# A change to a kernel

A Trainium2 kernel in raw Bass. Each change is traced through the code before it is run; then its result is given, and at the end why.

## The inputs

The reference program's inputs, by name, type and shape:

~~~text
L0_attn_x: float32 [8, 256, 128]
L0_attn_wq: float32 [128, 128]
L0_attn_wk: float32 [128, 128]
L0_attn_wv: float32 [128, 128]
L0_attn_wgq: float32 [128, 64]
L0_attn_wgk: float32 [128, 64]
L0_attn_wgv: float32 [128, 64]
L0_attn_r_out_w: float32 [64, 128]
L0_attn_gate_local_w: float32 [16, 8]
L0_attn_gate_remote_w: float32 [16, 8]
L0_attn_w_out: float32 [128, 128]
L0_ffn_Wg: float32 [128, 8]
L0_ffn_bg: float32 [8]
L0_ffn_W1: float32 [8, 128, 512]
L0_ffn_b1: float32 [8, 512]
L0_ffn_W2: float32 [8, 512, 128]
L0_ffn_b2: float32 [8, 128]
L0_c: float32 [8, 128]
L0_wmod: float32 [128, 768]
L1_attn_Wq: float32 [128, 128]
L1_attn_Wk: float32 [128, 128]
L1_attn_Wv: float32 [128, 128]
L1_attn_Wo: float32 [128, 128]
L1_ffn_w_gate: float32 [352, 128]
L1_ffn_w_up: float32 [352, 128]
L1_ffn_w_down: float32 [128, 352]
L1_c: float32 [8, 128]
L1_wmod: float32 [128, 768]
~~~

## The kernel

This version passes the check below. Parts that the changes do not touch are left out, as marked.

~~~python
from contextlib import ExitStack
import concourse.bass as bass
from concourse import mybir
ALU = mybir.AluOpType
ACT = mybir.ActivationFunctionType
BF16 = mybir.dt.bfloat16
F32 = mybir.dt.float32
I32 = mybir.dt.int32
F32R = mybir.dt.float32r
AX = mybir.AxisListType.X
P = 128
C = 128
B = 8
T = 2
# ... lines 15 to 18 left out
E = 8
HC = 4
FH = 352
FCH = [(0, 128), (128, 128), (256, 96)]
NEG = -1e30
PAD = 64
K_ID = 0
# ... lines 26 to 34 left out
K_END = K_TRI + 64
MODT = [(0, 0), (0, 1), (0, 3), (0, 4), (1, 0), (1, 1)]
def wait(eng, sem, value):
    if isinstance(value, int) and value <= 0:
        return
    eng.wait_ge(sem, value)
# ... lines 41 to 43 left out
    def __init__(self, eng, sem, start=0):
        self.eng, self.sem, self.n, self.it, self.per = eng, sem, start, None, 0
# ... lines 46 to 57 left out
def has(b, lo, hi):
    return not isinstance(b, int) or lo <= b < hi
# ... lines 60 to 67 left out
        for par in range(2):
# ... lines 69 to 78 left out
        last = nc.vector.bn_stats(stats[:, t, :], m["x"][:, t, :])
# ... lines 80 to 83 left out
        last = nc.vector.bn_aggr(mv[:, t, :], stats[:, t, :])
    last.then_inc(m["s_first_mv"], 1)
def first_rstd(nc, pool, m, i):
# ... lines 87 to 92 left out
    nc.gpsimd.tensor_tensor(rstd[:], veps[:, 0:T], m["mhalf"][:, 0:T], ALU.pow).then_inc(m["s_first_pool"], 1)
# ... lines 94 to 100 left out
def setup(nc, io, m, loads):
    with ExitStack() as ctx:
        def sb(name, shape, dt=F32):
            return ctx.enter_context(nc.sbuf_tensor(name, shape, dt))
        def sem(name):
            return ctx.enter_context(nc.semaphore(name))
        c_sb = sb("c_sb", [B, 2, C])
        c_exp = sb("c_exp", [B, 2, C])
        c_sig = sb("c_sig", [B, 2, C])
# ... lines 110 to 127 stand in the diff
        @block.sync
        def _(sp):
            sp.dma_start(c_sb[:, 0, :], io["L0_c"]).then_inc(s_c, 16)
            sp.dma_start(c_sb[:, 1, :], io["L1_c"]).then_inc(s_c, 16)
            sp.dma_start(con[:], io["constants"]).then_inc(s_con, 16)
            sp.dma_start(wmod[0][:], io["L0_wmod"]).then_inc(s_wm, 16)
            sp.dma_start(wmod[1][:], io["L1_wmod"]).then_inc(s_wm, 16)
            sp.dma_start(m["x"][:], io["L0_attn_x"].rearrange("b (t p) f -> p (b t) f", p=P)).then_inc(loads["x"], 16)
# ... lines 136 to 153 stand in the diff
            act.dma_start(gcol[:, 0:1], io["L0_attn_gate_local_w"].rearrange("h (d a) -> (h d) a", a=1)).then_inc(s_wq, 16)
            act.dma_start(gcol[:, 1:2], io["L0_attn_gate_remote_w"].rearrange("h (d a) -> (h d) a", a=1)).then_inc(s_wq, 16)
            act.wait_ge(s_c, 32)
            nc.scalar.activation(c_exp[:], c_sb[:], ACT.Exp, scale=-1.0).then_inc(s_exp, 1)
            act.dma_start(m["wgq"][:], io["L0_attn_wgq"]).then_inc(s_w0, 16)
            act.dma_start(m["wgk"][:], io["L0_attn_wgk"]).then_inc(s_w0, 16)
            act.dma_start(m["wgv"][:], io["L0_attn_wgv"]).then_inc(s_w0, 16)
            act.dma_start(m["rout"][:], io["L0_attn_r_out_w"]).then_inc(s_w0, 16)
            act.dma_start(m["wo0"][:], io["L0_attn_w_out"]).then_inc(s_w0, 16)
# ... lines 163 to 169 stand in the diff
            act.wait_ge(s_w0, 16 * 7)
        @block.gpsimd
        def _(pool):
            link = Chain(pool, s_pool)
            nc.gpsimd.memset(m["hT"][:], 0.0)
            nc.gpsimd.memset(m["mhalf"][:], -0.5)
# ... lines 176 to 182 stand in the diff
                    last = nc.gpsimd.memset(m["GV"][k][64 * r:64 * r + 64, :, 9 * r + 8:9 * r + 9], 1.0)
                link(last)
            first_rstd(nc, pool, m, 0)
        @block.vector
        def _(dve):
            link = Chain(dve, s_chain)
            dve.wait_ge(s_exp, 1)
            link(nc.vector.tensor_scalar_add(c_sig[:], c_exp[:], 1.0))
            link(nc.vector.reciprocal(c_exp[:], c_sig[:]))
            nc.vector.tensor_tensor(c_silu[:], c_sb[:], c_exp[:], ALU.mult).then_inc(s_dve, 1)
            dve.wait_ge(s_pe, 1)
            nc.vector.tensor_copy(cT[:], ps[4][:, 0:2 * B].rearrange("p (l b) -> p l b", l=2)).then_inc(s_dve, 1)
            dve.wait_ge(s_wq, 16 * 3)
            dve.wait_ge(s_con, 16)
            for i in range(2):
                nc.vector.tensor_scalar(G[:, i, :], con[:, K_H:K_H + H], gcol[:, i:i + 1], None, ALU.mult)
            dve.wait_ge(s_pe, 2)
            nc.vector.tensor_copy(wqT0[:], ps[7][:, 0:128]).then_inc(s_dve, 1)
# ... lines 201 to 204 left out
            dve.wait_ge(s_pe, 3)
# ... lines 206 to 214 left out
            nc.vector.tensor_scalar_add(mod8[:, 1, 4 * C:5 * C], mod8[:, 1, 4 * C:5 * C], 1.0).then_inc(s_dve, 1)
            dve.wait_ge(loads["x"], 16)
            first_stats(nc, dve, m, 0)
            dve.wait_ge(s_pe, 4)
            for i, j in MODT:
# ... lines 220 to 232 stand in the diff
            pe.wait_ge(s_con, 16)
            pe.wait_ge(s_dve, 1)
            for i in range(2):
                last = nc.tensor.transpose(ps[4][:, B * i:B * i + B], c_silu[:, i, :], con[0:B, 0:B])
            last.then_inc(s_pe, 1)
            pe.wait_ge(s_wq, 16 * 3)
            nc.tensor.transpose(ps[7][:, 0:128], m["wq0"][:], ident).then_inc(s_pe, 1)
            pe.wait_ge(s_dve, 2)
            pe.wait_ge(s_wm, 32)
            for i in range(2):
                for j in range(2):
                    last = nc.tensor.matmul(ps[2 * i + j][0:B, 0:384], cT[:, i, :], wmod[i][:, 384 * j:384 * j + 384],
                                            start=True, stop=True)
            last.then_inc(s_pe, 1)
            for i, j in MODT:
                last = nc.tensor.matmul(ps[5][:, 48 * i + B * j:48 * i + B * j + B], wmod[i][:, C * j:C * j + C], cT[:, i, :],
                                        start=True, stop=True)
# ... lines 250 to 260 stand in the diff
    J = P // W
    KW = 2 * W
# ... lines 263 to 267 left out
    JOBS = ([(0, "V1", 0), (0, "T", 1), (1, "K", 1), (1, "RT", -1), (2, "Q0", 1), (2, "R", -1), (3, "Q1", 1), (3, "GA", 1),
# ... lines 269 to 272 left out
    with ExitStack() as ctx:
        def sb(name, shape, dt=F32):
            return ctx.enter_context(nc.sbuf_tensor(f"a{layer}_{name}", shape, dt))
        def pb(name):
            return ctx.enter_context(nc.psum_tensor(f"a{layer}_{name}", [P, 512], F32))
        def sem(name):
            return ctx.enter_context(nc.semaphore(f"a{layer}_{name}"))
# ... lines 280 to 311 left out
        hT, GV, con, identb, modT, x = (m[k] for k in ["hT", "GV", "con", "identb", "modT", "x"])
# ... lines 313 to 316 left out
        ident = con[:, K_ID:K_ID + 128]
        bankS = [pb("S0"), pb("S1")]
        bankT = [pb("T0"), pb("T1")]
# ... lines 320 to 322 left out
        filled = {name: sem(f"{name}_filled") for name in NAMES}
        read = {name: sem(f"{name}_read") for name in NAMES}
        s_scores, s_shift, s_prob, s_tr, s_pT, s_pv, s_oev = [sem(n) for n in [
            "scores_ready", "shifted", "probs_ready", "probs_transposed", "pT_ready", "pv_done", "O_read"]]
        NOE = NU if L0 else T
        s_mv, s_rstd, s_xn, s_pool4, s_rem, s_comb, s_x, s_loc, s_h2, s_coef = [sem(n) for n in [
# ... lines 329 to 335 stand in the diff
            away = (k - lag) // NU
            return NU * b + (k - lag), b + away, (k - lag) % NU, away
        def kind(u):
            return u % NT == 1, (u % NT) // 2
        @block.gpsimd
        def _(pool):
# ... lines 342 to 349 left out
                link(nc.gpsimd.tensor_tensor(rstd[:], veps[:], m["mhalf"][:, 0:T], ALU.pow))
# ... lines 351 to 407 left out
        def _(dve):
# ... lines 409 to 449 left out
            def read_o(n, b, u):
# ... lines 451 to 462 left out
                if lat:
# ... lines 464 to 466 left out
                    nc.vector.tensor_tensor(rem[:, t, :].rearrange("p (h d) -> p h d", d=HD), o[:, :, 0:8],
                                            recl[:].unsqueeze(2).to_broadcast([P, LATH, HD]), ALU.mult).then_inc(s_oev, 1)
# ... lines 469 to 489 left out
            def scale_remote(b):
# ... lines 491 to 493 left out
                nc.vector.tensor_tensor(remote[:].rearrange("p t (h d) -> p t h d", d=HD),
                                        bank_of["R"][:, 0:256].rearrange("p (t h d) -> p t h d", t=T, d=HD),
                                        coef[:, 1].unsqueeze(3).to_broadcast([P, T, H, HD]), ALU.mult).then_inc(read["R"], 1)
            def gate_y(b):
                dve.wait_ge(filled["Y"], b + 1)
                wait(dve, s_x, b)
                nc.vector.tensor_tensor(yg[:], bank_of["Y"][:, 0:256].rearrange("p (t c) -> p t c", t=T),
# ... lines 501 to 507 stand in the diff
                if has(ub, 0, B):
                    softmax_shift(n, u, (NU * par + u) % 4)
                if L0 and k == 3 and has(b - 1, 0, B):
                    scale_remote(b - 1)
                n3, ub3, u3, _ = near(b, k, 3)
# ... lines 513 to 518 left out
                    read_o(n3, ub3, u3)
                if k == 2 and has(b - 1, 0, B):
# ... lines 521 to 526 stand in the diff
            def prologue():
                stats_of(1)
            run(dve, NU, slot, prologue, [link])
        @block.scalar
        def _(act):
# ... lines 532 to 569 left out
            def slot(b, k, par):
# ... lines 571 to 574 left out
                n1, ub1, u1, _ = near(b, k, 1)
# ... lines 576 to 579 left out
                if has(b, 0, B):
                    n, _, u, _ = near(b, k, 0)
# ... lines 582 to 591 left out
        def _(pe):
            def bank_free(b, i):
                if not isinstance(b, int):
                    q = (i - 2) % len(JOBS)
                    _, name, db = JOBS[q]
                    pe.wait_ge(read[name], b + db + (1 if q < i else 0))
                    return
                for q in range(i % 2, len(JOBS), 2):
                    _, name, db = JOBS[q]
# ... lines 601 to 639 left out
                        last = nc.tensor.matmul(bank[:, 256 + 32 * t:288 + 32 * t], hT[:, PAD + P * t:PAD + P * t + P], m["WG"][:],
                                                start=True, stop=True)
# ... lines 642 to 696 left out
            def values(n, b, u, par):
# ... lines 698 to 716 left out
                        out, rhs = bankO[t][:, 18 * h:18 * h + 18], V[par][:, 2 * t:2 * t + 2, h, :]
                    last = nc.tensor.matmul(out, lhsT, rhs, start=True, stop=True)
# ... lines 719 to 724 stand in the diff
                nn, ubn, un, awayn = near(b, k, -1)
                if has(ubn, 0, B):
                    scores(nn, ubn, un, (par + awayn) % 2)
                n2, ub2, u2, away2 = near(b, k, 2)
                for step in range(2):
                    for i, name, jb in todo[step:step + 1]:
# ... lines 731 to 736 left out
def build(nc, io, out):
    with ExitStack() as ctx:
        def sb(name, shape, dt=F32):
            return ctx.enter_context(nc.sbuf_tensor(name, shape, dt))
        m = {
            "con": sb("con", [P, K_END]), "identb": sb("identb", [P, P], BF16), "maskb": sb("maskb", [P, K_Q0 - K_LOC0], BF16),
            "x": sb("x", [P, B * T, C]), "modT": sb("modT", [P, 2, 6, B]),
            "gates0": sb("gates0", [P, B, 2 * C]), "rows1": sb("rows1", [P, B, 4 * C]),
            "wq0": sb("wq0", [P, C]), "wk0": sb("wk0", [P, C]), "wv0": sb("wv0", [P, C]), "wo0": sb("wo0", [P, C]),
# ... lines 746 to 758 stand in the diff
        for name in ["s_first_stats", "s_first_mv", "s_first_pool", "s_first_rstd"]:
            m[name] = ctx.enter_context(nc.semaphore(name))
# ... lines 761 to 767 stand in the diff
        attention(nc, m, 1)
        quant_ffn(nc, m, loads, out)
PRODUCTS = [(0, 1), (1, 0), (0, 0)]
def experts(nc, io, m, loads):
    with ExitStack() as ctx:
        def sb(name, shape, dt=F32):
            return ctx.enter_context(nc.sbuf_tensor(f"e_{name}", shape, dt))
        def pb(name):
            return ctx.enter_context(nc.psum_tensor(f"e_{name}", [P, 512], F32))
        def sem(name):
            return ctx.enter_context(nc.semaphore(f"e_{name}"))
        stats, mv, veps, rstd = sb("stats", [P, T, 6]), sb("mv", [P, T, 2]), sb("veps", [P, T]), sb("rstd", [P, T])
        xn = sb("xn", [P, T, C])
        hTe = [sb(f"hT{k}", [P, T * P]) for k in range(2)]
# ... lines 782 to 789 left out
        top, lg, ex, tot = sb("top", [P, T]), sb("lg", [P, T, E]), sb("ex", [P, T, E]), sb("tot", [P, T])
# ... lines 791 to 793 left out
        bankF = pb("F")
        x, con, modT = m["x"], m["con"], m["modT"]
        ident = con[:, K_ID:K_ID + 128]
        s_hid, s_gelu, s_y, s_acc, s_ff, s_fe, s_mv, s_rstd, s_xn, s_lg, s_ex, s_sel, s_x, s_dch, s_pch = [sem(n) for n in [
            "hidden_ready", "gelu_done", "y_ready", "accumulated", "front_filled", "front_read", "stats_ready", "rstd_ready",
            "xn_ready", "logits_ready", "exp_ready", "weights_ready", "x_updated", "dve_chain", "pool_chain"]]
        s_hTs, s_w1h, s_w1s = [sem(n) for n in ["features_split", "w1_high", "w1_split"]]
        NF = 4
        fronts = [(1, "T"), (2, "G"), (5, "ST"), (6, "B2")]
        job = {name: i for i, (_, name) in enumerate(fronts)}
        block = ctx.enter_context(nc.Block())
        @block.sync
        def _(sp):
            for i, n in enumerate(["w_gate", "w_up"]):
                sp.dma_start(m["wraw1"][:, i, 0:2, :], io["L1_ffn_" + n][0:256, :].rearrange("(k p) f -> p k f", p=P)).then_inc(loads["q"], 16)
                sp.dma_start(m["wraw1"][0:96, i, 2, :], io["L1_ffn_" + n][256:FH, :]).then_inc(loads["q"], 16)
            sp.dma_start(m["wraw2"][:], io["L1_ffn_w_down"]).then_inc(loads["q"], 16)
        @block.gpsimd
        def _(pool):
            link = Chain(pool, s_pch)
            link.per_pair = 4
            def rstd_of(b):
                pool.wait_ge(s_mv, b)
                settle(pool)
                link(nc.gpsimd.tensor_scalar_add(veps[:], mv[:, :, 1], 1e-5))
                nc.gpsimd.tensor_tensor(rstd[:], veps[:], m["mhalf"][:, 0:T], ALU.pow).then_inc(s_rstd, 1)
            def update(b, par):
                pool.wait_ge(s_acc, E * (b + 1))
                wait(pool, s_x, b)
                link(nc.gpsimd.tensor_tensor(yg[:], acc[par][:], m["gates0"][:, b, C:2 * C].unsqueeze(1).to_broadcast([P, T, C]),
                                             ALU.mult))
                xt = x[:, bass.ds(T * b, T), :]
                nc.gpsimd.tensor_tensor(xt, xt, yg[:], ALU.add).then_inc(s_x, 1)
            def slot(b, k, par):
                if k == 0 and has(b, 1, B + 1):
                    update(b - 1, 1 - par)
                if k == 7 and has(b, -1, B - 2):
                    rstd_of(b + 2)
# ... lines 832 to 844 stand in the diff
                for t in range(T):
                    last = nc.vector.bn_stats(stats[:, t, :], x[:, T * b + t, :])
# ... lines 847 to 851 left out
            def normalise(b):
                dve.wait_ge(s_rstd, b)
                wait(dve, s_ff, NF * (b - 1) + 1)
                for t in range(T):
                    last = nc.vector.tensor_scalar(xn[:, t, :], x[:, T * b + t, :], mv[:, t, 0:1], rstd[:, t:t + 1],
                                                   ALU.subtract, ALU.mult)
# ... lines 858 to 866 stand in the diff
                link(nc.vector.reciprocal(tot[:], tot[:]))
                link(nc.vector.tensor_tensor(prb[:], ex[:], tot[:].unsqueeze(2).to_broadcast([P, T, E]), ALU.mult))
                other = prb[:].unsqueeze(2).to_broadcast([P, T, E, E])
                own = prb[:].unsqueeze(3).to_broadcast([P, T, E, E])
# ... lines 871 to 881 left out
                nc.vector.tensor_tensor(sel[par][:], prb[:], tot[:].unsqueeze(2).to_broadcast([P, T, E]), ALU.mult).then_inc(s_sel, 1)
            def accumulate(n, b, e, par):
                dve.wait_ge(s_y, n + 1)
                if e == 0:
                    dve.wait_ge(s_fe, NF * (b + 1))
# ... lines 887 to 893 left out
            def split_features(b, par):
                dve.wait_ge(s_fe, NF * b + 1)
                wait(dve, s_hid, HC * E * (b - 1))
                link(nc.vector.tensor_copy(hTs[par][0][:], hTe[par][:]))
                nc.vector.tensor_tensor(hTs[par][1][:], hTe[par][:], hTs[par][0][:].bitcast(F32), ALU.subtract).then_inc(s_hTs, 1)
            def split_weights(e):
                dve.wait_ge(s_w1h, e + 1)
                nc.vector.tensor_tensor(w1s[1][:, e], m["w1"][:, e], w1s[0][:, e].bitcast(F32), ALU.subtract).then_inc(s_w1s, 1)
            def slot(b, k, par):
# ... lines 903 to 917 left out
                if isinstance(b, int) and b == B - 2:
                    if k == 0:
                        dve.wait_ge(loads["q"], 16 * 5)
                    m["qw1"].step(k, 0, chain_w1, m["wraw1"][:].rearrange("p a k (g j) -> p (a k g) j", j=16))
                    m["qw2"].step(k, 0, chain_w2, m["wraw2"][:].rearrange("p (g j) -> p g j", j=16))
                if isinstance(b, int) and b == B - 1 and k == 0:
                    m["qw1"].rescale(dve, nc.vector, 0, m["wq"][:])
                    m["qw2"].rescale(dve, nc.vector, 0, m["wdq"][:])
                if isinstance(b, int) and b == B - 1 and k == 2:
# ... lines 927 to 932 stand in the diff
                logits(0)
                select(0, 0)
                stats_of(1)
            run(dve, E, slot, prologue, [link], 0, 1)
        @block.scalar
        def _(act):
            def feed_h(b, par):
                act.wait_ge(s_ff, NF * b + 1)
                nc.scalar.activation(hTe[par][:], bankF[:, 0:T * P], ACT.Identity,
                                     bias=modT[:, 0, 3, bass.ds(b, 1)], scale=modT[:, 0, 4, bass.ds(b, 1)]).then_inc(s_fe, 1)
            def gelu(n, e, par):
                wait(act, s_y, n - 1)
                for c in range(HC):
                    act.wait_ge(s_hid, HC * n + c + 1)
                    nc.scalar.activation(hid[e % 2][:, c, :], bankH[c][:, 0:T * P], ACT.Gelu_apprx_tanh,
                                         bias=m["b1T"][:, HC * e + c:HC * e + c + 1]).then_inc(s_gelu, 1)
            def high_weights(e):
                nc.scalar.copy(w1s[0][:, e], m["w1"][:, e]).then_inc(s_w1h, 1)
            def fronts_of(b, k, par):
                if k == 1:
                    feed_h(b, par)
                if k == 3:
                    act.wait_ge(s_fe, NF * b + job["G"] + 1)
                    wait(act, s_sel, b)
                    nc.scalar.activation(ex[:], lg[:], ACT.Exp).then_inc(s_ex, 1)
                if k == 5:
                    act.wait_ge(s_ff, NF * b + job["ST"] + 1)
                    nc.scalar.copy(selT[:], bankF[0:E, 0:T * P]).then_inc(s_fe, 1)
                if k == 6:
                    act.wait_ge(s_ff, NF * b + job["B2"] + 1)
                    wait(act, s_acc, E * (b - 1) + 1)
                    nc.scalar.copy(b2s[:], bankF[:, 0:T * C].rearrange("p (t c) -> p t c", t=T)).then_inc(s_fe, 1)
            def slot(b, k, par):
                e, nb = (k + 1) % E, b + (k + 1) // E
                if isinstance(b, int) and b == 0 and k < E - 3:
# ... lines 968 to 973 stand in the diff
                    first_norm(nc, act, m, 2)
            def prologue():
                act.wait_ge(loads["ffn"], 16 * 5)
                for e in range(2):
                    high_weights(e)
                for k in (1, 3):
# ... lines 980 to 987 stand in the diff
            def front(b, par, name):
                i = job[name]
                wait(pe, s_fe, NF * b + i)
                if name == "T":
                    first = isinstance(b, int) and b == 0
                    if not first:
                        pe.wait_ge(s_xn, b)
                    for t in range(T):
# ... lines 996 to 1004 stand in the diff
                    for t in range(T):
                        last = nc.tensor.transpose(bankF[0:E, P * t:P * t + P], sel[par][:, t, :], ident)
                else:
                    for t in range(T):
                        last = nc.tensor.matmul(bankF[:, C * t:C * t + C], selT[:, P * t:P * t + P], m["b2"][:], start=True, stop=True)
                last.then_inc(s_ff, 1)
            def hidden(n, e, par):
                for c in range(HC):
                    wait(pe, s_gelu, HC * (n - 1) + c + 1)
# ... lines 1014 to 1017 left out
            def output(n, e):
                pe.wait_ge(s_gelu, HC * (n + 1))
# ... lines 1020 to 1025 left out
            def slot(b, k, par):
                e, db = (k + 1) % E, (k + 1) // E
                if has(b + db, 0, B):
                    if db:
                        pe.wait_ge(s_hTs, b + 2)
                    if isinstance(b, int) and b == 0 and k < E - 1:
                        pe.wait_ge(s_w1s, e + 1)
# ... lines 1033 to 1038 stand in the diff
                            front(b + 1, 1 - par, name)
            def prologue():
                pe.wait_ge(loads["ffn"], 16 * 5)
                for _, name in fronts[0:2]:
                    front(0, 0, name)
# ... lines 1044 to 1051 stand in the diff
ROUND = 1.5 * 2.0 ** 22
class Chain2:
    def __init__(self, eng, sem, per_pair):
        self.eng, self.sem, self.n, self.it, self.per, self.per_pair = eng, sem, 0, None, 0, per_pair
    def mark(self, ins):
        ins.then_inc(self.sem, 1)
        self.n += 1
    def meet(self):
        self.eng.wait_ge(self.sem, self.n if self.it is None else self.it * self.per + self.n)
    enter, leave = Chain.enter, Chain.leave
class Quantiser:
    STEPS = 7
    def __init__(self, nc, ctx, name, n):
        def sb(s, shape):
            return ctx.enter_context(nc.sbuf_tensor(f"{name}_{s}", shape, F32))
# ... lines 1067 to 1069 left out
        self.scaled, self.rounded, self.done, self.chain = (ctx.enter_context(nc.semaphore(f"{name}_{s}"))
                                                            for s in ("scaled", "rounded", "quantised", "chain"))
    def step(self, k, i, chain, src3):
        v = self.nc.vector
        blocks = [P, self.n // 16, 16]
        if k > 0:
            chain.meet()
        if k == 0:
            wait(chain.eng, self.done, i)
            chain.mark(v.tensor_reduce(self.sc[:], src3, AX, ALU.max, apply_absolute_value=True))
        elif k == 1:
            chain.mark(v.tensor_scalar(self.sc[:], self.sc[:], 1.0 / 6.0, 1e-12, ALU.mult, ALU.max))
        elif k == 2:
            chain.mark(v.reciprocal(self.rs[:], self.sc[:]))
        elif k == 3:
            v.scalar_tensor_tensor(self.v[:].rearrange("p (g k) -> p g k", k=16), src3, TIE,
                                   self.rs[:].unsqueeze(2).to_broadcast(blocks), ALU.mult, ALU.mult).then_inc(self.scaled, 1)
        elif k == 4:
            chain.eng.wait_ge(self.scaled, i + 1)
            chain.mark(v.tensor_scalar(self.mag[:].bitcast(I32), self.v[:].bitcast(I32), EXPONENT, None, ALU.bitwise_and))
        elif k == 5:
            chain.mark(v.tensor_scalar(self.mag[:], self.mag[:], 1.0, ROUND, ALU.max, ALU.mult))
        elif k == 6:
            chain.mark(v.tensor_tensor(self.sum[:], self.v[:], self.mag[:], ALU.add))
        else:
            v.tensor_tensor(self.grid[:], self.sum[:], self.mag[:], ALU.subtract).then_inc(self.rounded, 1)
    def rescale(self, eng, v, i, out):
        eng.wait_ge(self.rounded, i + 1)
        v.tensor_tensor(out.rearrange("p (g k) -> p g k", k=16), self.grid[:].rearrange("p (g k) -> p g k", k=16),
                        self.sc[:].unsqueeze(2).to_broadcast([P, self.n // 16, 16]), ALU.mult).then_inc(self.done, 1)
def quant_ffn(nc, m, loads, out):
    with ExitStack() as ctx:
        def sb(name, shape, dt=F32):
            return ctx.enter_context(nc.sbuf_tensor(f"q_{name}", shape, dt))
        def sem(name):
            return ctx.enter_context(nc.semaphore(f"q_{name}"))
# ... lines 1106 to 1108 left out
        hq, hqT = sb("hq", [P, T * C]), sb("hqT", [P, T, P])
# ... lines 1110 to 1119 left out
        qx = Quantiser(nc, ctx, "qx", T * C)
        qu = Quantiser(nc, ctx, "qu", T * FH)
        x, con, rows = m["x"], m["con"], m["rows1"]
        ident = con[:, K_ID:K_ID + 128]
        (s_wT, s_wTe, s_xT, s_xTe, s_gu, s_sg, s_u, s_uT, s_uTe, s_y, s_yg, s_x, s_mv, s_rstd, s_xn, s_h, s_out, s_dch,
         s_pch) = [sem(n) for n in ["w_transposed", "w_ready", "x_transposed", "xT_ready", "gate_up_ready", "silu_ready", "u_ready",
                                    "u_transposed", "uT_ready", "y_ready", "yg_ready", "x_updated", "stats_ready", "rstd_ready",
                                    "xn_ready", "h_ready", "stored", "dve_chain", "pool_chain"]]
        block = ctx.enter_context(nc.Block())
        @block.sync
        def _(sp):
            for b in range(B):
                sp.wait_ge(s_x, b + 2)
                sp.dma_start(out[b].rearrange("(t p) f -> p t f", p=P), x[:, T * b:T * b + T, :]).then_inc(s_out, 16)
            sp.wait_ge(s_out, 16 * B)
        @block.gpsimd
        def _(pool):
            link = Chain(pool, s_pch)
            link.per_pair = 2 * 3
            def rstd_of(b):
                pool.wait_ge(s_mv, b)
                wait(pool, s_xn, b - 1)
                settle(pool)
                nc.gpsimd.tensor_scalar_mul(negmean[:], mv[:, :, 0], -1.0)
                link(nc.gpsimd.tensor_scalar_add(veps[:], mv[:, :, 1], 1e-5))
                link(nc.gpsimd.tensor_tensor(rstd[:], veps[:], m["mhalf"][:, 0:T], ALU.pow))
                nc.gpsimd.tensor_tensor(shift[:], rstd[:], negmean[:], ALU.mult).then_inc(s_rstd, 1)
            def modulate(b):
                first = isinstance(b, int) and b == 0
                if not first:
                    pool.wait_ge(s_xn, b)
                link(nc.gpsimd.tensor_tensor(xm[:], (m["first_xn"] if first else xn)[:], rows[:, b, 2 * C:3 * C].unsqueeze(1).to_broadcast([P, T, C]), ALU.mult))
# ... lines 1152 to 1162 stand in the diff
                if has(b, 1, B + 1):
                    pool.wait_ge(s_yg, b)
                    xt = x[:, bass.ds(T * (b - 1), T), :]
                    nc.gpsimd.tensor_tensor(xt, xt, yg[:], ALU.add).then_inc(s_x, 1)
            def prologue():
                nc.gpsimd.memset(yg[:], 0.0).then_inc(s_x, 1)
                for b in range(3):
# ... lines 1170 to 1175 stand in the diff
            link = Chain(dve, s_dch)
            link.per_pair = 2
            chain_x = Chain2(dve, qx.chain, 2 * 6)
            chain_u = Chain2(dve, qu.chain, 2 * 6)
            h3 = h[:].rearrange("p t (g k) -> p (t g) k", k=16)
# ... lines 1181 to 1188 left out
                    last = nc.vector.bn_aggr(mv[:, t, :], stats[:, t, :])
                last.then_inc(s_mv, 1)
# ... lines 1191 to 1201 stand in the diff
                    dve.wait_ge(s_sg, b + 1)
                    wait(dve, qu.scaled, b)
                    nc.vector.tensor_tensor(u[:].rearrange("p (t f) -> p t f", t=T), guv[:, :, 1, 0:FH], sg[:], ALU.mult)\
# ... lines 1205 to 1214 stand in the diff
                if has(b, 1, B + 1):
                    dve.wait_ge(s_y, b)
                    dve.wait_ge(s_x, b)
                    nc.vector.tensor_tensor(yg[:], bankY[:, 0:T * C].rearrange("p (t c) -> p t c", t=T),
                                            rows[:, b - 1, 3 * C:4 * C].unsqueeze(1).to_broadcast([P, T, C]), ALU.mult)\
                        .then_inc(s_yg, 1)
# ... lines 1221 to 1227 stand in the diff
        def _(act):
            def normalise(b):
# ... lines 1230 to 1235 left out
            def move_x(b):
                act.wait_ge(s_xT, b + 1)
                wait(act, s_gu, b)
                nc.scalar.copy(hqT[:], bankX[:, 0:T * P].rearrange("p (t q) -> p t q", t=T)).then_inc(s_xTe, 1)
            def silu(b):
                act.wait_ge(s_gu, b + 1)
                nc.scalar.activation(sg[:], guv[:, :, 0, 0:FH], ACT.Silu).then_inc(s_sg, 1)
# ... lines 1243 to 1267 left out
        def _(pe):
# ... lines 1269 to 1345 left out
def kernel(**inputs):
# ... lines 1347 to 1350 left out
    arrays, io = {}, {}
    for name in _INS:
        a = np.ascontiguousarray(inputs[name])
        arrays[f"in_{name}"] = a
        io[name] = nc.dram_tensor(f"in_{name}", a.shape, mybir.dt.from_np(a.dtype), kind="ExternalInput").ap()
    arrays["constants"] = constants(np)
    io["constants"] = nc.dram_tensor("constants", (P, K_END), F32, kind="ExternalInput").ap()
# ... lines 1358 to 1361 left out
~~~

## The check

Each version is built for the chip and then run in the instruction-level simulator with its race detector on. The run must end, and the outputs must be finite and agree with the reference within bounds. A version can fail by a data race, a semaphore race, a deadlock, NaN or inf, wrong values, a read of memory that it has not written, or a refusal by the build. The simulator fills memory that was never written with NaN and refuses most reads of bytes that still belong to an earlier tile.

## Change 1, to the kernel above

~~~diff
--- before.py
+++ after.py
@@ -110,18 +110,16 @@
         c_silu = sb("c_silu", [B, 2, C])
         cT = sb("cT", [P, 2, B])
         wmod = [sb(f"wmod{i}", [P, 6 * C]) for i in range(2)]
-        mod8 = sb("mod8", [B, 2, 6 * C])
+        mod8 = m["mod8"]
         gsgn = sb("gsgn", [B, 2, 2, C])
         gabs = sb("gabs", [B, 2, 2, C])
         wqT0 = sb("wqT0", [P, C])
         gcol = sb("gcol", [P, 2])
         G = sb("G", [P, 2, H])
-        wraw = sb("wraw", [P, 4, C])
-        b1row = sb("b1row", [E * HC, C])
         ps = [ctx.enter_context(nc.psum_tensor(f"su{i}", [P, 512], F32)) for i in range(8)]
-        s_con, s_c, s_wm, s_wq, s_w0, s_w1, s_exp, s_pe, s_dve, s_chain, s_pool, s_mod = [
-            sem(n) for n in ["ld_const", "ld_c", "ld_wmod", "ld_wq0", "ld_w0", "ld_w1", "c_exp_done", "pe_filled", "dve_done",
-                             "dve_chain", "pool_done", "mod_stored"]]
+        s_con, s_c, s_wm, s_wq, s_w0, s_exp, s_pe, s_dve, s_chain, s_pool = [
+            sem(n) for n in ["ld_const", "ld_c", "ld_wmod", "ld_wq0", "ld_w0", "c_exp_done", "pe_filled", "dve_done",
+                             "dve_chain", "pool_done"]]
         con = m["con"]
         ident = con[:, K_ID:K_ID + 128]
         block = ctx.enter_context(nc.Block())
@@ -136,18 +134,10 @@
             sp.dma_start(m["wk0"][:], io["L0_attn_wk"]).then_inc(s_w0, 16)
             sp.dma_start(m["wv0"][:], io["L0_attn_wv"]).then_inc(s_w0, 16)
             for i, n in enumerate(["Wq", "Wk", "Wv", "Wo"]):
-                sp.dma_start(wraw[:, i, :], io["L1_attn_" + n]).then_inc(s_w1, 16)
-            sp.dma_start(b1row[:], io["L0_ffn_b1"].rearrange("e (c p) -> (e c) p", p=P)).then_inc(s_w1, 16)
+                sp.dma_start(m["wraw"][:, i, :], io["L1_attn_" + n]).then_inc(loads["w1"], 16)
+            sp.dma_start(m["b1row"][:], io["L0_ffn_b1"].rearrange("e (c p) -> (e c) p", p=P)).then_inc(loads["w1"], 16)
             sp.wait_ge(s_dve, 4)
-            sp.dma_start(m["mod_dram"], mod8[:]).then_inc(s_mod, 16)
-            sp.wait_ge(s_mod, 16)
-            rows = m["mod_dram"].rearrange("b l (a j c) -> b l a j c", a=2, j=3)
-            for a in range(2):
-                sp.dma_start(m["gates0"][:, :, C * a:C * a + C], rows[:, 0, a, 2, :].unsqueeze(0).to_broadcast([P, B, C]))\
-                    .then_inc(loads["rows"], 16)
-            sp.dma_start(m["rows1"][:], m["mod_dram"][:, 1, 2 * C:6 * C].unsqueeze(0).to_broadcast([P, B, 4 * C]))\
-                .then_inc(loads["rows"], 16)
-            sp.wait_ge(loads["x"], 16)
+            sp.dma_start(m["mod_dram"], mod8[:]).then_inc(loads["mod"], 16)
         @block.scalar
         def _(act):
             act.dma_start(m["wq0"][:], io["L0_attn_wq"]).then_inc(s_wq, 16)
@@ -163,7 +153,7 @@
             act.dma_start(m["w1"][:], io["L0_ffn_W1"].rearrange("e f n -> f e n")).then_inc(loads["ffn"], 16)
             act.dma_start(m["w2"][:], io["L0_ffn_W2"].rearrange("e (c p) f -> p (e c) f", p=P)).then_inc(loads["ffn"], 16)
             act.dma_start(m["wg"][:], io["L0_ffn_Wg"]).then_inc(loads["ffn"], 16)
-            act.dma_start(m["bg"][:], io["L0_ffn_bg"].rearrange("(a e) -> a e", a=1)).then_inc(loads["ffn"], 16)
+            act.dma_start(m["bg"][:], io["L0_ffn_bg"].rearrange("(a e) -> a e", a=1).to_broadcast([P, E])).then_inc(loads["ffn"], 16)
             act.dma_start(m["b2"][:], io["L0_ffn_b2"]).then_inc(loads["ffn"], 16)
             act.wait_ge(loads["x"], 16)
             first_norm(nc, act, m, 0)
@@ -176,7 +166,6 @@
             for k in range(2):
                 last = nc.gpsimd.memset(m["GV"][k][:], 0.0)
             link(last)
-            link(nc.gpsimd.memset(m["ones"][:], 1.0))
             link(nc.gpsimd.memset(m["wraw1"][96:128, :, 2, :], 0.0))
             for r in range(2):
                 for k in range(2):
@@ -220,13 +209,7 @@
                 last = nc.vector.tensor_scalar_add(m["modT"][:, i, j, :], ps[5][:, 48 * i + B * j:48 * i + B * j + B],
                                                    1.0 if j % 3 == 1 else 0.0)
             dve.wait_ge(s_pe, 5)
-            nc.vector.tensor_copy(m["WG"][:], ps[4][:, 0:32])
-            dve.wait_ge(s_pe, 6)
-            for j in range(2):
-                nc.vector.tensor_copy(m["WqD1"][:, :, j, :], ps[6][:, 0:128].rearrange("p (g f) -> p g f", g=2))
-            nc.vector.tensor_copy(m["w1T"][:], ps[6][:, 128:512].rearrange("p (w f) -> p w f", w=3))
-            dve.wait_ge(s_pe, 7)
-            nc.vector.tensor_copy(m["b1T"][:], ps[7][:, 0:E * HC]).then_inc(s_dve, 1)
+            nc.vector.tensor_copy(m["WG"][:], ps[4][:, 0:32]).then_inc(s_dve, 1)
             dve.wait_ge(s_dve, 5)
         @block.tensor
         def _(pe):
@@ -250,11 +233,6 @@
             last.then_inc(s_pe, 1)
             pe.wait_ge(s_dve, 3)
             nc.tensor.matmul(ps[4][:, 0:32], wqT0[:], G[:].rearrange("p a h -> p (a h)"), start=True, stop=True).then_inc(s_pe, 1)
-            pe.wait_ge(s_w1, 16 * 5)
-            for i in range(4):
-                last = nc.tensor.transpose(ps[6][:, 128 * i:128 * i + 128], wraw[:, i, :], ident)
-            last.then_inc(s_pe, 1)
-            nc.tensor.transpose(ps[7][:, 0:E * HC], b1row[:], con[0:E * HC, 0:E * HC]).then_inc(s_pe, 1)
 def attention(nc, m, layer):
     L0 = layer == 0
     W = 32 if L0 else 64
@@ -329,7 +307,19 @@
             "stats_ready", "rstd_ready", "xn_ready", "pooled_ready", "rem_ready", "comb_ready", "x_updated",
             "local_done", "windows_ready", "coef_ready"]]
         s_ones, s_dch, s_pch = sem("ones_set"), sem("dve_chain"), sem("pool_chain")
+        s_turned, s_taken = sem("later_weights_transposed"), sem("later_weights_read")
+        loads = m["loads"]
         block = ctx.enter_context(nc.Block())
+        if L0:
+            @block.sync
+            def _(sp):
+                sp.wait_ge(loads["mod"], 16)
+                rows = m["mod_dram"].rearrange("b l (a j c) -> b l a j c", a=2, j=3)
+                for a in range(2):
+                    sp.dma_start(m["gates0"][:, :, C * a:C * a + C], rows[:, 0, a, 2, :].unsqueeze(0).to_broadcast([P, B, C]))\
+                        .then_inc(loads["rows"], 16)
+                sp.dma_start(m["rows1"][:], m["mod_dram"][:, 1, 2 * C:6 * C].unsqueeze(0).to_broadcast([P, B, 4 * C]))\
+                    .then_inc(loads["rows"], 16)
         def jobs(b, k):
             return [(name, b + db) for at, name, db in JOBS if at == k and has(b + db, 0, B)]
         def near(b, k, lag):
@@ -501,7 +491,7 @@
                                         gates_b[:, b, 0:C].unsqueeze(1).to_broadcast([P, T, C]), ALU.mult).then_inc(read["Y"], 1)
             def slot(b, k, par):
                 if L0 and k == 0 and isinstance(b, int) and b == 1:
-                    dve.wait_ge(m["ld_rows"], 16 * 3)
+                    dve.wait_ge(loads["rows"], 16 * 3)
                 if k == GATE[0] and has(b - GATE[1], 0, B):
                     gate_y(b - GATE[1])
                 n, ub, u, _ = near(b, k, 0)
@@ -521,6 +511,12 @@
                     combine(b - 1, 1 - par)
                 if k == (3 if L0 else 5) and has(b, 0, B - 2):
                     stats_of(b + 2)
+                if L0 and isinstance(b, int) and b == -1 and k == 4:
+                    dve.wait_ge(s_turned, 1)
+                    for j in range(2):
+                        nc.vector.tensor_copy(m["WqD1"][:, :, j, :], bankT[0][:, 0:128].rearrange("p (g f) -> p g f", g=2))
+                    nc.vector.tensor_copy(m["w1T"][:], bankT[0][:, 128:512].rearrange("p (w f) -> p w f", w=3))
+                    nc.vector.tensor_copy(m["b1T"][:], bankT[1][:, 0:E * HC]).then_inc(s_taken, 1)
                 if isinstance(b, int) and b == B and k == 1:
                     dve.wait_ge(s_x, 1)
                     first_stats(nc, dve, m, 2 * layer + 1)
@@ -719,6 +715,13 @@
                 last.then_inc(s_pv, 1)
             def slot(b, k, par):
                 todo = [(i, name, b + db) for i, (at, name, db) in enumerate(JOBS) if at == k]
+                if L0 and isinstance(b, int) and b == -1 and k == 4:
+                    pe.wait_ge(loads["w1"], 16 * 5)
+                    for i in range(4):
+                        nc.tensor.transpose(bankT[0][:, 128 * i:128 * i + 128], m["wraw"][:, i, :], ident)
+                    nc.tensor.transpose(bankT[1][:, 0:E * HC], m["b1row"][:], con[0:E * HC, 0:E * HC]).then_inc(s_turned, 1)
+                if L0 and isinstance(b, int) and b == 0 and k == 1:
+                    pe.wait_ge(s_taken, 1)
                 n1, ub1, u1, away1 = near(b, k, 1)
                 if has(ub1, 0, B):
                     turn(n1, u1, (NU * ((par + away1) % 2) + u1) % 4)
@@ -746,13 +749,13 @@
             "wgq": sb("wgq", [P, 64]), "wgk": sb("wgk", [P, 64]), "wgv": sb("wgv", [P, 64]), "rout": sb("rout", [64, C]),
             "WG": sb("WG", [P, 32]), "WqD0": sb("WqD0", [P, 4, 4, 32]), "WqD1": sb("WqD1", [P, 2, 2, 64]),
             "w1T": sb("w1T", [P, 3, C]), "b1T": sb("b1T", [P, E * HC]),
-            "w1": sb("w1", [P, E, HC * P]), "w2": sb("w2", [P, E * HC, C]), "wg": sb("wg", [P, E]), "bg": sb("bg", [1, E]),
-            "b2": sb("b2", [E, C]), "wraw1": sb("wraw1", [P, 2, 3, C]), "wraw2": sb("wraw2", [P, FH]),
-            "hT": sb("hT", [P, PAD + T * P + PAD]), "ones": sb("ones", [1, P]), "mhalf": sb("mhalf", [P, 2]),
+            "w1": sb("w1", [P, E, HC * P]), "w2": sb("w2", [P, E * HC, C]), "wg": sb("wg", [P, E]), "bg": sb("bg", [P, E]),
+            "b2": sb("b2", [E, C]), "wraw1": sb("wraw1", [P, 2, 3, C]), "wraw": sb("wraw", [P, 4, C]), "mod8": sb("mod8", [B, 2, 6 * C]), "b1row": sb("b1row", [E * HC, C]), "wraw2": sb("wraw2", [P, FH]),
+            "hT": sb("hT", [P, PAD + T * P + PAD]), "mhalf": sb("mhalf", [P, 2]),
             "GV": [sb(f"GV{k}", [P, 4, 18]) for k in range(2)],
         }
-        loads = {k: ctx.enter_context(nc.semaphore(f"ld_{k}")) for k in ["x", "ffn", "q", "rows"]}
-        m["ld_rows"] = loads["rows"]
+        loads = {k: ctx.enter_context(nc.semaphore(f"ld_{k}")) for k in ["x", "ffn", "q", "rows", "w1", "mod"]}
+        m["loads"] = loads
         for name, shape in [("stats", [P, T, 6]), ("mv", [P, T, 2]), ("veps", [P, 2 * T]), ("rstd", [P, T]), ("shift", [P, T]),
                             ("xn", [P, T, C])]:
             m["first_" + name] = sb("first_" + name, shape)
@@ -761,7 +764,6 @@
         m["qw1"], m["qw2"] = Quantiser(nc, ctx, "qw1", 2 * 3 * C), Quantiser(nc, ctx, "qw2", FH)
         m["wq"], m["wdq"] = sb("wq", [P, 2 * 3 * C]), sb("wdq", [P, FH])
         m["mod_dram"] = nc.dram_tensor("modulation", (B, 2, 6 * C), F32, kind="Internal").ap()
-        m["ld_x"] = loads["x"]
         setup(nc, io, m, loads)
         attention(nc, m, 0)
         experts(nc, io, m, loads)
@@ -832,13 +834,13 @@
                 if isinstance(b, int) and b == B - 1 and k == 2:
                     first_rstd(nc, pool, m, 2)
             def prologue():
-                pool.wait_ge(m["ld_rows"], 16 * 3)
+                pool.wait_ge(loads["rows"], 16 * 3)
                 rstd_of(1)
             run(pool, E, slot, prologue, [link], 0, 1)
         @block.vector
         def _(dve):
             link = Chain(dve, s_dch)
-            link.per_pair = 2 * (13 + 1)
+            link.per_pair = 2 * (13 + 2)
             chain_w1, chain_w2 = Chain2(dve, m["qw1"].chain, 0), Chain2(dve, m["qw2"].chain, 0)
             def stats_of(b):
                 wait(dve, s_xn, b - 1)
@@ -858,9 +860,11 @@
                 last.then_inc(s_xn, 1)
             def logits(b):
                 dve.wait_ge(s_ff, NF * b + job["G"] + 1)
-                l3 = bankF[:, 0:T * E].rearrange("p (t e) -> p t e", t=T)
-                link(nc.vector.tensor_reduce(top[:], l3, AX, ALU.max))
-                nc.vector.tensor_tensor(lg[:], l3, top[:].unsqueeze(2).to_broadcast([P, T, E]), ALU.subtract).then_inc(s_fe, 1)
+                wait(dve, s_ex, b)
+                link(nc.vector.tensor_tensor(lg[:], bankF[:, 0:T * E].rearrange("p (t e) -> p t e", t=T),
+                                             m["bg"][:].unsqueeze(1).to_broadcast([P, T, E]), ALU.add))
+                link(nc.vector.tensor_reduce(top[:], lg[:], AX, ALU.max))
+                nc.vector.tensor_tensor(lg[:], lg[:], top[:].unsqueeze(2).to_broadcast([P, T, E]), ALU.subtract).then_inc(s_fe, 1)
             def select(b, par):
                 dve.wait_ge(s_ex, b + 1)
                 link(nc.vector.tensor_reduce(tot[:], ex[:], AX, ALU.add))
@@ -927,6 +931,7 @@
                     dve.wait_ge(s_x, 1)
                     first_stats(nc, dve, m, 2)
             def prologue():
+                dve.wait_ge(loads["ffn"], 16 * 5)
                 split_weights(0)
                 split_features(0, 0)
                 split_weights(1)
@@ -968,6 +973,9 @@
                     high_weights(k + 3)
                 if has(nb, 0, B):
                     gelu(E * b + k + 1, e, par)
+                if isinstance(b, int) and b == 0 and k == 0:
+                    for job_slot in (5, 6):
+                        fronts_of(0, job_slot, 0)
                 if has(b, 0, B - 1):
                     fronts_of(b + 1, k, 1 - par)
                 if isinstance(b, int) and b == B - 1 and k == 4:
@@ -980,8 +988,6 @@
                     fronts_of(0, k, 0)
                 gelu(0, 0, 0)
                 high_weights(2)
-                for k in (5, 6):
-                    fronts_of(0, k, 0)
             run(act, E, slot, prologue, ahead=0, after=1)
         @block.tensor
         def _(pe):
@@ -996,9 +1002,8 @@
                         last = nc.tensor.transpose(bankF[:, P * t:P * t + P], (m["first_xn"] if first else xn)[:, t, :], ident)
                 elif name == "G":
                     for t in range(T):
-                        out = bankF[:, E * t:E * t + E]
-                        nc.tensor.matmul(out, hTe[par][:, P * t:P * t + P], m["wg"][:], start=True, stop=False)
-                        last = nc.tensor.matmul(out, m["ones"][:], m["bg"][:], start=False, stop=True)
+                        last = nc.tensor.matmul(bankF[:, E * t:E * t + E], hTe[par][:, P * t:P * t + P], m["wg"][:],
+                                                start=True, stop=True)
                 elif name == "ST":
                     pe.wait_ge(s_sel, b + 1)
                     settle(pe)
@@ -1033,6 +1038,9 @@
                     hidden(E * b + k + 1, e, (par + db) % 2)
                 if has(b, 0, B):
                     output(E * b + k, k)
+                if isinstance(b, int) and b == 0 and k == 0:
+                    for _, name in fronts[2:4]:
+                        front(0, 0, name)
                 if has(b, 0, B - 1):
                     for at, name in fronts:
                         if at == k:
@@ -1044,8 +1052,6 @@
                 pe.wait_ge(s_w1s, 1)
                 pe.wait_ge(s_hTs, 1)
                 hidden(0, 0, 0)
-                for _, name in fronts[2:4]:
-                    front(0, 0, name)
             run(pe, E, slot, prologue, ahead=0, after=1)
 TIE = 1.0 - 2.0 ** -24
 EXPONENT = 0x7F800000
@@ -1152,11 +1158,16 @@
                 wait(pool, qx.scaled, b)
                 nc.gpsimd.tensor_tensor(h[:], xm[:], rows[:, b, C:2 * C].unsqueeze(1).to_broadcast([P, T, C]), ALU.add)\
                     .then_inc(s_h, 1)
+            def rescale_x(b):
+                wait(pool, s_xT, b)
+                qx.rescale(pool, nc.gpsimd, b, hq[:])
             def slot(after, k, par):
                 b = after - 1
                 if has(b, 0, B - 3):
                     rstd_of(b + 3)
                     modulate(b + 3)
+                if has(b, 0, B - 2):
+                    rescale_x(b + 2)
                 if has(b, 0, B):
                     wait(pool, s_uT, b)
                     qu.rescale(pool, nc.gpsimd, b, uq[:])
@@ -1170,6 +1181,8 @@
                     if b > 0:
                         rstd_of(b)
                     modulate(b)
+                    if b > 0:
+                        rescale_x(b - 1)
             run(pool, 1, slot, prologue, [link], -1, 2)
         @block.vector
         def _(dve):
@@ -1191,11 +1204,7 @@
             def step_x(k, b):
                 if k == 0:
                     dve.wait_ge(s_h, b + 1)
-                if k < 8:
-                    qx.step(k, b, chain_x, h3)
-                else:
-                    wait(dve, s_xT, b)
-                    qx.rescale(dve, nc.vector, b, hq[:])
+                qx.step(k, b, chain_x, h3)
             def slot(after, k, par):
                 b = after - 1
                 if has(b, 0, B):
@@ -1205,10 +1214,10 @@
                         .then_inc(s_u, 1)
                 if has(b, 0, B - 3):
                     stats_of(b + 3)
-                for k in range(9):
+                for k in range(8):
                     if has(b, 0, B - 2):
                         step_x(k, b + 2)
-                    if has(b, 0, B) and k < 8:
+                    if has(b, 0, B):
                         if k == 0:
                             dve.wait_ge(s_u, b + 1)
                         qu.step(k, b, chain_u, u3)
@@ -1221,7 +1230,7 @@
             def prologue():
                 for b in range(1, 3):
                     stats_of(b)
-                    for k in range(9):
+                    for k in range(8):
                         step_x(k, b - 1)
             run(dve, 1, slot, prologue, [link, chain_x, chain_u], -1, 2)
         @block.scalar
~~~

### Trace

1. Hunks in order.
 - Setup: `mod8`, `wraw`, `b1row` become `m[...]` tensors. `s_w1` becomes `loads["w1"]` and `s_mod` becomes `loads["mod"]`. The three row loads and sync's wait on `x` leave.
 - `bg` is loaded broadcast to [128, 8]; the `ones` memset leaves.
 - The vector copies of `WqD1`, `w1T`, `b1T` and the tensor transposes into `ps[6]`, `ps[7]` leave setup.
 - Attention: new `s_turned`, `s_taken`; a sync block for layer 0 with the row loads; transposes into `bankT[0]`, `bankT[1]` and copies out at b=-1, k=4; a wait at b=0, k=1.
 - Build: the allocations and `m["loads"]`.
 - Experts: `logits` adds `bg` on the vector engine, `per_pair` 2*14 becomes 2*15, and the first `ST` and `B2` fronts move from prologue to slot b=0, k=0.
 - Quant: `qx.rescale` moves from vector to Pool.

2. Setup counts. `s_dve`: 1 for `c_silu`, 2 for `cT`, 3 for `wqT0`, 4 for `mod8`, 5 now on the `WG` copy. `dve.wait_ge(s_dve, 5)` still closes the block, and `WG` follows the `modT` writes on the same FIFO engine. `s_pe`: `c` transposes 1, `wq0` 2, modulation matmuls 3, `MODT` 4, `WG` matmul 5; the removed waits are exactly 6 and 7. Of the removed sync waits, `loads["x"]` at 16 is also waited by act and dve before their reads.

3. Does a load outlive a buffer freed at the end of setup? The loads possibly still in flight touch `m["wraw"]`, `m["b1row"]`, `m["mod8"]` and expert weights. All are allocated in `build`, and their semaphores `loads[...]` too. `s_w0` is waited at 112 (five act loads plus `wk0`, `wv0`). Nothing local is left pending.

4. Row loads. Sync waits `loads["mod"]` at 16, the full count of the one DMA into `mod_dram`; the Trainium skill's page "DMA: Bandwidth & Descriptors" says the full increment means the data landed. Three DMAs then bring `loads["rows"]` to 48. Vector waits 48 at b=1, k=0; Pool waits 48 in the experts prologue. `loads` is bound in attention by `m["loads"]`, set before `setup`. The printed reader in layer 0 is `gate_y`, behind the same wait as before. Whether `GATE` is late enough is in an omitted line, unchanged by the diff.

5. Late transposes. Tensor at b=-1, k=4 waits `loads["w1"]` at 80: four `wraw` loads plus `b1row`, 5*16. Four [128,128] transposes fill `bankT[0]` columns 0 to 511, one 2 KiB bank; the fifth writes `bankT[1]` 0:32 from 32 partitions. One increment on the last covers all, since matmuls complete in program order. `ident` and `con[0:32, 0:32]` were loaded in setup.

6. Is another user of `bankT` active then? `turn` runs from `near(b, k, 1)`. At b=-1, k=4 its block is -1, outside 0..7; at b=0, k=0 it is (-1)//NU = -1, again outside. The first `turn` is at b=0, k=1, and `pe.wait_ge(s_taken, 1)` stands before it. `s_taken` is on the last vector copy, so both banks have been read. No bank conflict and no WAR.

7. Is slot (-1, 4) executed as integers? `run` is left out, as is NU. Jobs with db=1 need b=-1 to fill block 0. Integer b=1 is already required by the old row wait, so integer b=0 before it is consistent. `kind` uses `u % NT == 1` and `(u % NT)//2`, and `rem[:, t, :]` is filled per tile by the latent units, which suggests NT at least 3 and NU at least 6. Not certain from the printed lines; if k=4 did not exist the wait on `s_taken` would hang.

8. Cycle between tensor and vector there? Tensor's block is first in its k=4 slot and waits only on loads; all jobs through k=3 are issued before. Vector waits `s_turned` after the earlier parts of its slot. No printed wait before tensor's block needs a later vector action. `WqD1`, `w1T` and `b1T` are used by later phases, after `s_taken` and the block's end.

9. `bg`: the source [1, 8] is broadcast with step 0 over a size-one dimension, the destination is [128, 8]; a repeated source is allowed by the DMA page. Vector now waits `loads["ffn"]` at 80 (w1, w2, wg, bg, b2) before reading it.

10. `logits`: one PSUM input (`bankF[:, 0:16]`) and one SBUF input, legal. Link 1 after the add, link 2 after the max, then the in-place subtract increments `s_fe`. Two links against one before explain +1 per block, 14 to 15, doubled for a pair. Could `lg` be overwritten while exp of b-1 reads it? `wait(dve, s_ex, b)`: exp of b-1 brings `s_ex` to b; b=0 skips. Closed. The stop flag on the `G` matmul is now alone and correct; `m["ones"]` has no printed reader left.

11. Moved fronts. After prologue `s_ff`=2, and `s_fe`=2 (T by act, G by vector). Slot (0,0): tensor does hidden(1), needing `s_w1s` 2 from the vector prologue and `s_gelu` 1..4 from gelu(0); then output(0), needing `s_gelu` 4. Front `ST` waits `s_fe` 2 and `s_sel` 1, from prologue `select(0, 0)`. `s_ff`=3 lets act copy `selT`, `s_fe`=3, `B2` gives `s_ff`=4, act gives `s_fe`=4. Act reaches this after gelu(1), fed by hidden(1), already issued.

12. Does vector block it? Accumulate for e=0 waits `s_y` 1 and `s_fe` 4, both reached without an accumulation. Front `T` of b=1 comes at k=1 and waits `s_fe` 4. The order T, G, ST, B2 and the counts hold.

13. Pool rescale, prologue. b=0: modulate gives `s_h` 1. Vector runs step_x 0..7 of block 0: `scaled` 1, `rounded` 1. Pool b=1: modulate waits `scaled` 1, gives `s_h` 2; `rescale_x(0)` waits `rounded` 1, gives `done` 1. Vector block 1 step 0 waits `s_h` 2 and `done` 1. Pool b=2 needs `s_mv` 2 (before vector's block 1) and `scaled` 2 (its step 3); then `rescale_x(1)` waits `s_xT` 1, the same wait vector formerly made in its prologue.

14. Middle trip, b=3: Pool `rstd_of(6)`, modulate(6) waits `scaled` 6 (vector step_x(3, 5)); vector's step 0 for 5 needs `s_h` 6 and `done` 5, both from Pool's b=2 slot. `rescale_x(5)` waits `rounded` 6 and `s_xT` 5, whose `hq` of block 4 was given in the previous slot. Then `qu.rescale(3)`. Vector's `qu.step` of 3 waits only the earlier `qu.done`. No cycle. Last: b=5 rescales block 7.

15. Hazards: does vector overwrite `sc` or `grid` while Pool reads? Step 0 waits `done` at i before writing `sc`; `grid` comes later in that chain. `hq` is guarded by `s_xT`. All operands are SBUF, and the same `rescale` already runs on Pool for `qu`, so Pool is legal. Marks per block stay 6 (k=0,1,2,4,5,6); removed k=8 had none.

16. Forecast: no fault follows from the printed lines. The riskiest access is the write of `bankT` at b=-1, closed by `pe.wait_ge(s_taken, 1)` before the first `turn`. The residue is the unseen `run` and NU.

Verdict before the run: it passes the check (chance of passing: 82 in 100).

### Result

The version passed the check.

## Why change 1 passed

A near version failed with a data race:

~~~text
RaceCondition: Single-core race (core 0)
WRITE(a0_Km1) without proper synchronization with prior op READ(mod8) that updates ld_mod to 16, but this WRITE only waited on ld_mod >= 0. The prior op is SDMA packets on HWDGE queue of SP (qSPDynamicHW) engines 0,1,2,3,4,5,6,7 (#13 on engine 0).
Prior Instruction I-66 :  SP DMACopy wait:S[dve_done]>=4 out=[dt.float32@modulation_set:[[1536, 8], [1, 1536]]] in=[dt.float32@mod8_set:[[1536, 8], [1, 1536]]] queue=qSPDynamicHW mode=Copy oob_is_err=True cce_op=AluOpType.bypass single_packet=False ant_dge_precooked=True  update:S[ld_mod]+=16
[cut]
~~~

From that version to this one:

~~~diff
--- before.py
+++ after.py
@@ -111,5 +111,5 @@
         cT = sb("cT", [P, 2, B])
         wmod = [sb(f"wmod{i}", [P, 6 * C]) for i in range(2)]
-        mod8 = sb("mod8", [B, 2, 6 * C])
+        mod8 = m["mod8"]
         gsgn = sb("gsgn", [B, 2, 2, C])
         gabs = sb("gabs", [B, 2, 2, C])
@@ -751,5 +751,5 @@
             "w1T": sb("w1T", [P, 3, C]), "b1T": sb("b1T", [P, E * HC]),
             "w1": sb("w1", [P, E, HC * P]), "w2": sb("w2", [P, E * HC, C]), "wg": sb("wg", [P, E]), "bg": sb("bg", [P, E]),
-            "b2": sb("b2", [E, C]), "wraw1": sb("wraw1", [P, 2, 3, C]), "wraw": sb("wraw", [P, 4, C]), "b1row": sb("b1row", [E * HC, C]), "wraw2": sb("wraw2", [P, FH]),
+            "b2": sb("b2", [E, C]), "wraw1": sb("wraw1", [P, 2, 3, C]), "wraw": sb("wraw", [P, 4, C]), "mod8": sb("mod8", [B, 2, 6 * C]), "b1row": sb("b1row", [E * HC, C]), "wraw2": sb("wraw2", [P, FH]),
             "hT": sb("hT", [P, PAD + T * P + PAD]), "mhalf": sb("mhalf", [P, 2]),
             "GV": [sb(f"GV{k}", [P, 4, 18]) for k in range(2)],
~~~

The easiest place to break is the store `sp.dma_start(m["mod_dram"], mod8[:]).then_inc(loads["mod"], 16)`. The change removes `sp.wait_ge(s_mod, 16)` from setup, so the DMA may still be reading `mod8` when setup's `ExitStack` frees its local tensors and attention allocates over the same bytes. The wait that remains, `sp.wait_ge(loads["mod"], 16)`, stands on the sync queue in attention and holds back only the row loads; by itself it orders no other engine.

The near version kept `mod8 = sb("mod8", [B, 2, 6 * C])` in setup. Its message names that pair: READ(mod8) by SP DMA I-66, and WRITE(a0_Km1), an attention tensor, which "only waited on ld_mod >= 0".

Here `mod8 = m["mod8"]` and the entry `"mod8": sb("mod8", [B, 2, 6 * C])` in `build` keep the bytes alive through every phase, so no attention tensor can be laid over them. `wraw` and `b1row` would have the same hazard as setup locals, since `loads["w1"]` is now waited for only in attention; they too live in `m`. The deciding rule comes from the message and the code: a freed buffer's pending DMA read must be ordered before the next owner's write. The kernel before the change was protected by the `s_mod` wait inside setup.

On a chip. No chip run of this version is shown, and a pass in the simulator leaves that open.

The trace in hindsight. The forecast was right. Step 3 decided it: it asked whether a pending load outlives a buffer freed at setup's end and closed it on `m["wraw"]`, `m["b1row"]` and `m["mod8"]` being allocated in `build`. It spoke of "loads", while the `mod8` transfer is a store that reads it. Step 16 ranks risks and states no fact that the run refutes, but "The riskiest access is the write of `bankT` at b=-1" passes over the lifetime of `mod8`, where the near version broke. Recounted and right: `s_dve` 5, `s_pe` 5, `loads["w1"]` 80, rows 48, and the `s_fe` and `s_ff` sequence. Step 7 rested on the omitted `run` and NU; the pass settles that the slot is reached and nothing hangs. Step 4 left `GATE` open; the pass settles it in the simulator.

To carry over. When a change moves the wait for a DMA out of the scope that owns its buffer, check that the buffer, source as well as destination, outlives that wait, because a wait on the issuing queue does not by itself order other engines' writes to reused bytes.
